# A change to a kernel

A Trainium2 kernel in raw Bass. Each change is traced through the code before it is run; then its result is given, and at the end why.

## The inputs

The reference program's inputs, by name, type and shape:

~~~text
x: float32 [16, 256, 512]
ctx_2048: float32 [16, 256, 512]
L0_attn_ln_gamma: float32 [512]
L0_attn_ln_beta: float32 [512]
L0_attn_W_in: float32 [1536, 512]
L0_attn_b_in: float32 [1536]
L0_attn_short_w: float32 [1536, 3]
L0_attn_short_b: float32 [1536]
L0_attn_k: float32 [512, 1024]
L0_attn_conv_bias: float32 [512]
L0_attn_W_out: float32 [512, 512]
L0_attn_b_out: float32 [512]
L0_xattn_ssm_kernel: float32 [32, 512]
L0_xattn_D: float32 [32]
L0_ffn_w1: float32 [2048, 512]
L0_ffn_w2: float32 [512, 2048]
~~~

## The kernel

This version passes the check below. Parts that the changes do not touch are left out, as marked.

~~~python
from contextlib import ExitStack
import concourse.bass as bass
from concourse import mybir
ALU = mybir.AluOpType
ACT = mybir.ActivationFunctionType
AX_X = mybir.AxisListType.X
F32 = mybir.dt.float32
F16 = mybir.dt.float16
BF16 = mybir.dt.bfloat16
U32 = mybir.dt.uint32
P = 128
T, B, D = 16, 256, 512
DC = D // P
E = 3 * D
EC = E // P
F = 2048
FC = F // P
TAPS = 3
WRAP = 2 * T
G8 = P // T
GROUPS = D // G8
HALF = B // P
QUAD = 4
NQ = T // QUAD
H, HD, L = 32, 8, 512
# ... lines 26 to 31 stand in the diff
TINY = 1e-30
HALF_ONE = 1536.0
LOW_HALF = 12582912.0 + 0x6600
def view(ap, offset, *dims):
    return bass.AP(ap.tensor, ap.offset + offset, [ap.ap[0], *[list(d) for d in dims]])
UNROLL = 4
def hyena_block(nc, w, early, dram):
# ... lines 39 to 41 left out
    X1, V, X0 = range(3)
# ... lines 43 to 48 left out
    PARTS = 4
    with ExitStack() as ctx:
        def sb(name, shape, dt=F32):
            return ctx.enter_context(nc.sbuf_tensor(name, shape, dt))
        def ps(name, shape, dt=F32):
            return ctx.enter_context(nc.psum_tensor(name, shape, dt))
        def sem(name):
            return ctx.enter_context(nc.semaphore(name))
        x_quad = sb("x_quad", [P, 2, QUAD, D])
# ... lines 58 to 62 left out
        conv_all = sb("conv_all", [P, 3, T, P])
        conv = [conv_all[:, n, :, :] for n in range(3)]
        v_tok = sb("v_tok", [P, P * T])
        v_ct = sb("v_ct", [P, T, P])
        y = sb("y", [P, DC, T, P])
        res, res_stored = early["res"], early["res_stored"]
# ... lines 69 to 78 left out
        ones = sb("ones", [P, P])
        sums = sb("sums", [P, 2, PARTS])
        total = sb("total", [P, 2])
        rms = sb("rms", [P, 2])
        wout_raw = view(v_tok[:, :], 0, (D, DC), (1, D))
        vectors = view(w["block_diag"][:, :, :], T * (DC - 1) * P, (D, 4), (1, D))
        gamma_bc, beta_bc = vectors[:, 0, :], vectors[:, 1, :]
        product = [vectors[:, 2, :], vectors[:, 3, :]]
# ... lines 87 to 99 stand in the diff
        x_rstd0 = sem("x_rstd0")
        x_rstd = sem("x_rstd")
        x_normed = sem("x_normed")
        x_turned = sem("x_turned")
# ... lines 104 to 111 left out
        vx_done = sem("vx_done")
        v_stored = sem("v_stored")
        v_loaded = sem("v_loaded")
        c_stored = sem("c_stored")
        c_loaded = sem("c_loaded")
        ch_full = sem("ch_full")
        ch_copied = sem("ch_copied")
        y_done = sem("y_done")
# ... lines 120 to 134 left out
        consts_made = sem("consts_made")
# ... lines 136 to 138 left out
        ssm_stored = sem("ssm_stored")
# ... lines 140 to 149 left out
        w_hi_done = sem("w_hi_done")
# ... lines 151 to 156 stand in the diff
        summed = sem("summed")
        mean_made = sem("mean_made")
        rms_made = sem("rms_made")
# ... lines 160 to 174 stand in the diff
        SCALE_AT = {2: 1, 7: 2, 12: 3}
        WOUT_AT = 2
        def raw_w_in(e):
            return view(x_quad[:, :, :, :], e * D, (1, D)) if e < 2 * QUAD else res[:, e - 2 * QUAD, :]
        FIRST_TURNS = KINDS + DC * NQ + DC + KINDS
# ... lines 180 to 203 left out
        with nc.Block() as block:
            @block.sync
            def _(sp):
# ... lines 207 to 212 left out
                def load_res(R):
                    hf, t = divmod(R, T)
                    if R >= 4:
                        sp.wait_ge(res_stored[R % 4], 16 * (R // 4))
                    sp.dma_start(res[:, R % 4, :], dram["x"][t, b_rows(hf), :]).then_inc(res_loaded[R % 4], 16)
# ... lines 218 to 221 left out
                def regroup(hf, cc):
                    ck = hf * DC + cc
                    vs = dram["v_scratch"]
                    half = T // 2
                    for pr in range(2):
                        if pr == 0 and ck >= 2:
                            sp.wait_ge(v_loaded, 16 * (ck - 1))
                        sp.wait_ge(vx_done, 2 * ck + pr + 1)
                        sp.dma_start(bass.AP(vs.tensor, (ck % 2) * P * T * P + (T - 1 - pr * half) * P, [[T * P, P], [-P, half], [1, P]]),
                                     conv[V][:, pr * half:(pr + 1) * half, :]).then_inc(v_stored, 16)
                    sp.wait_ge(v_stored, 2 * 16 * (ck + 1))
                    if ck >= 1:
                        sp.wait_ge(ch_full, chain_counts(hf, cc))
                    sp.dma_start(v_ct[:, :, :], bass.AP(vs.tensor, (ck % 2) * P * T * P, [[P, P], [G8 * T * P, T], [1, P]])).then_inc(v_loaded, 16)
                def bring_back(hf, cc):
                    cs = dram["c_scratch"]
                    k = hf * DC + cc
                    if k >= 1:
                        sp.wait_ge(c_loaded, 16 * k)
                    sp.wait_ge(ch_copied, 4 * (hf * DC + cc + 1))
                    sp.dma_start(bass.AP(cs.tensor, 0, [[P, P], [G8 * T * P, T], [1, P]]),
                                 v_tok[:, :].rearrange("p (g b) -> p g b", b=P)).then_inc(c_stored, 16)
                    if hf == 0:
                        sp.wait_ge(x_turned, DC * NQ)
                    else:
# ... lines 247 to 271 stand in the diff
                        sp.dma_start(raw_w_in(KINDS * cc + k), dram["W_in"][e * P:(e + 1) * P, :]).then_inc(win_loaded[cc], 16)
                load_w_in(0)
                for src, tile in ((dram["ln_beta"], beta_bc), (dram["ln_gamma"], gamma_bc)):
                    sp.dma_start(tile, bass.AP(src.tensor, 0, [[0, P], [1, D]])).then_inc(gb_loaded, 16)
# ... lines 276 to 312 left out
                load_quad(NQ + 1)
                sp.wait_ge(bd_zeroed, 2)
                fill_blocks(T * (DC - 1), T)
                bring_back(0, 1)
                regroup(0, 2)
# ... lines 318 to 349 stand in the diff
                    hf, q = divmod(Q, NQ)
                    if q == 0:
                        pe.wait_ge(ch_copied, 4 * hf * DC - 3 + dc)
# ... lines 353 to 399 left out
                            last = nc.tensor.matmul(turn_bank[(first + k) % 4][:, i, :], w["block_diag"][:, T * cc + j, :], v_ct[:, j, :],
                                                    start=True, stop=True)
# ... lines 402 to 419 left out
                def turn_w_in(cc):
                    for k in range(KINDS):
# ... lines 422 to 425 left out
                        elif cc >= 2 and k == 0:
                            pe.wait_ge(ch_copied, 4 * (cc - 1))
                        for dc in range(DC):
                            last = nc.tensor.transpose(w_bank(e)[:, dc, :], raw_w_in(e)[:, dc * P:(dc + 1) * P], w["ident"][:, :])
                        last.then_inc(w_turned, 1)
                def turn_w_out():
                    pe.wait_ge(wout_loaded, 16)
                    for j in range(DC):
                        pe.wait_ge(*turn_read(KINDS + DC * NQ + j - 4))
# ... lines 435 to 458 stand in the diff
                turn_quad(1)
                for hf in range(HALF):
                    for s in range(NSLOT):
                        slot(hf, s)
                        if hf == 0:
# ... lines 464 to 466 left out
                            if s == WOUT_AT:
# ... lines 468 to 473 stand in the diff
                                others = [(w_lo_done, KINDS * (cc + 2))] + [(wout_done, DC)] * (cc == 0)
                            elif hf > 0 and cc == 0:
                                quad = NQ * (hf + 1) - 1
                            if hf == 0 and cc == 0:
# ... lines 478 to 499 stand in the diff
                    q = Q % NQ
                    for dc in range(DC):
                        n = DC * Q + dc
                        act.wait_ge(x_turned, n + 1)
                        nc.scalar.copy(x_hi[:, dc, q * 512:(q + 1) * 512], x_bank(n)[:, :, :].rearrange("p t b -> p (t b)")).then_inc(x_hi_done, 1)
                def slot(hf, s):
# ... lines 506 to 509 left out
                    src = slot_bank[n % 2][:, :, :].rearrange("p q n -> p (q n)")
# ... lines 511 to 537 left out
                def scale_w_in(i):
                    act.wait_ge(unscales, i + 1)
                    for e in range(i * KINDS, (i + 1) * KINDS):
                        nc.scalar.activation(raw_w_in(e), raw_w_in(e), ACT.Copy, scale=row_inv[:, e:e + 1]).then_inc(win_scaled, 1)
                def copy_w_in(i):
                    for e in range(i * KINDS, (i + 1) * KINDS):
                        act.wait_ge(w_turned, e + 1)
                        nc.scalar.copy(w["w_hi"][:, :, e * P:(e + 1) * P], w_bank(e)[:, :, :]).then_inc(w_hi_done, 1)
                def copy_w_out():
                    for j in range(DC):
# ... lines 548 to 564 stand in the diff
                        bank = turn_bank[2 * (i % 2) + hh][:, :, :].rearrange("p a b -> p (a b)").bitcast(F16)
                        if i < PARTS:
                            out = view(w["w1_t"], (4 * i + 2 * hh) * P, (P, 2), (F, DC), (1, P))
# ... lines 568 to 574 stand in the diff
                split_hi(1)
                for hf in range(HALF):
                    for s in range(NSLOT):
                        slot(hf, s)
                        if hf == 0:
# ... lines 580 to 586 left out
                            if s in TURN_AT:
# ... lines 588 to 608 stand in the diff
            def _(dve):
# ... lines 610 to 694 left out
                    link(nc.vector.tensor_tensor(w["bias"][:, part], w["bias"][:, part], b_in_col[:, part], ALU.add))
# ... lines 696 to 698 left out
                def split_w_lo(i):
                    for e in range(i * KINDS, (i + 1) * KINDS):
                        dve.wait_ge(w_hi_done, e + 1)
                        nc.vector.tensor_tensor(w["w_lo"][:, :, e * P:(e + 1) * P], w_bank(e)[:, :, :],
                                                w["w_hi"][:, :, e * P:(e + 1) * P], ALU.subtract).then_inc(w_lo_done, 1)
                def long_kernels():
# ... lines 705 to 707 left out
                    link(nc.vector.tensor_copy(k_circle[:, :, T - 1:WRAP - 1], k_raw[:, :, 0:T]))
# ... lines 709 to 731 stand in the diff
                measure_w_in(0)
# ... lines 733 to 742 left out
                for hf in range(HALF):
                    more = hf + 1 < HALF
                    nxt = NQ * (hf + 1)
                    for s in range(NSLOT):
# ... lines 747 to 761 left out
                        elif s in (20, 21):
                            make_y(hf, s // 2 - 8, range(2 * (s % 2), 2 * (s % 2) + 2))
                        if more and s in QUAD_STATS_AT:
# ... lines 765 to 771 stand in the diff
                            norm_quad_stats(nxt + LATE_STATS_AT[t])
                        elif more and t in LATE_NORM_AT:
                            norm_quad(nxt + LATE_NORM_AT[t])
# ... lines 775 to 793 stand in the diff
                    pool.wait_ge(x_agg, QUAD * (Q + 1))
                    nc.gpsimd.tensor_scalar(rstd[:, Q, :], meanvar[:, Q, :, 1], EPS, None, ALU.add).then_inc(x_rstd0, 1)
                    pool.wait_ge(x_rstd0, Q + 1)
                    nc.gpsimd.tensor_tensor(rstd[:, Q, :], rstd[:, Q, :], w["neg_half"][:, 0:QUAD], ALU.pow).then_inc(x_rstd, 1)
                def res_rstd_of(R):
                    i = R % 2
                    pool.wait_ge(res_agg, R + 1)
# ... lines 801 to 804 left out
                    nc.gpsimd.tensor_tensor(r_rstd[:, i:i + 1], r_rstd[:, i:i + 1], w["neg_half"][:, 0:1], ALU.pow).then_inc(res_rstd, 1)
                def gamma_times(i):
                    for e in range(i * KINDS, (i + 1) * KINDS):
                        pool.wait_ge(beta_summed, e + 1)
                        nc.gpsimd.tensor_tensor(raw_w_in(e), raw_w_in(e), gamma_bc, ALU.mult).then_inc(times_gamma, 1)
                nc.gpsimd.memset(w["ident"][:, :], 0.0).then_inc(ident_made, 1)
                pool.wait_ge(ident_made, 1)
                nc.gpsimd.affine_select(out=w["ident"][:, :], in_=w["ident"][:, :], compare_op=ALU.not_equal, fill=1.0,
# ... lines 813 to 825 stand in the diff
                for i in range(1, DC):
                    gamma_times(i)
                pool.wait_ge(times_gamma, EC)
                nc.gpsimd.memset(w["block_diag"][:, T * (DC - 1):, :], 0.0).then_inc(bd_zeroed, 1)
                for hf in range(HALF):
                    more = hf + 1 < HALF
                    nxt = NQ * (hf + 1)
# ... lines 833 to 846 stand in the diff
        self.buf = c % 2
    def back(self, d):
        return Head(self.c - d, self.r)
    def exists(self):
        return self.r is not None or 0 <= self.c < H
    def count(self, per, j):
        v = per * self.c + j
        assert v >= 0
        return v if self.r is None else self.r * (UNROLL * per) + v
    def loads(self):
        v = 16 * (self.c // 2 + 1)
        return v if self.r is None else self.r * (8 * UNROLL) + v
    def index(self, engine):
        return self.c if self.r is None else engine.snap(self.r * UNROLL + self.c)
# ... lines 861 to 866 stand in the diff
def copy_twice(nc, out, bank):
    return nc.scalar.copy(out.rearrange("p n (r i) -> p n r i", r=2), view(bank, 0, (HD, LB * T), (0, 2), (1, HD)))
def near_pairs(nc, k, kx, kv):
    W2 = 2 * HD
    return nc.vector.tensor_tensor(view(kv, 0, (PAIRS, LB * T), (HD, 4), (1, HD)), view(k, 0, (HD, LB * T), (0, 4), (1, HD)),
                                   view(kx, 0, (W2, LB * T), (1, 4), (1, HD)), ALU.mult)
def far_pairs(nc, k, kx, kv):
# ... lines 874 to 880 stand in the diff
            return ctx.enter_context(nc.sbuf_tensor(name, shape, dt))
        def ps(name, shape, dt=F32):
            return ctx.enter_context(nc.psum_tensor(name, shape, dt))
        def sem(name):
# ... lines 885 to 891 stand in the diff
        z_up = sb("z_up", [P, 2, T, 4 * PLANE])
        z_dn = sb("z_dn", [P, 2, T, 4, HD])
# ... lines 894 to 919 left out
        o = sb("o", [P, 2, D])
        o_stats = sb("o_stats", [P, 6])
        o_mv = sb("o_mv", [P, 2])
        o_rstd = sb("o_rstd", [P, 1])
        o_shift = sb("o_shift", [P, 1])
        xq_low = view(xq_f[:, :].bitcast(F16), 0, (2, D))
        hq_low = view(hq_f[:, :].bitcast(F16), 0, (2, F))
        conv_bank = [ps(f"conv_bank{i}", [P, 2, 512]) for i in range(2)]
        back_bank = ps("back_bank", [P, 512])
        ctx_bank = ps("ctx_bank", [P, 512])
# ... lines 930 to 942 stand in the diff
        up2_done = sem("up2_done")
# ... lines 944 to 984 left out
        with nc.Block() as block:
            @block.sync
            def _(sp):
# ... lines 988 to 994 left out
                def load_x1(head):
                    start = load("x1_scratch", x1_tok, head, x1_loaded)
                    if head.c >= 2:
                        sp.wait_ge(x1_turned, head.back(2).count(1, 1))
                    start()
                def load_toep(head):
                    src = toeplitz(dram, head.index(sp))
# ... lines 1002 to 1008 left out
                def store(head):
                    dst = rows("out", head, sp)
                    sp.wait_ge(o_done, head.count(1, 1))
# ... lines 1012 to 1019 stand in the diff
                        load_x1(n.back(-2))
# ... lines 1021 to 1030 left out
            def _(pe):
                def turn_ctx(head):
# ... lines 1033 to 1035 left out
                    for lb in range(LB):
                        last = nc.tensor.transpose(ctx_bank[:, lb * P:(lb + 1) * P], ctx_rev[:, head.buf, lb * P:(lb + 1) * P], w["ident"][:, :])
                    last.then_inc(ctx_turned, 1)
                def turn_x1(head):
                    pe.wait_ge(x1_loaded[head.buf], head.loads())
                    if head.c >= 2:
                        pe.wait_ge(a_steps, head.back(2).count(3, 1))
                    elif head.c == 1:
                        pe.wait_ge(qx_done, 1)
                    for lb in range(LB):
# ... lines 1046 to 1051 stand in the diff
                            pe.wait_ge(kv_done, head.count(1, 1))
                        if tb >= 2:
                            pe.wait_ge(z_done, head.count(4, tb - 1))
                        elif head.c >= 1:
                            pe.wait_ge(z_done, head.back(1).count(4, tb + 3))
                    for sb_ in blocks:
                        for hh in range(2):
                            last = nc.tensor.matmul(view(conv_bank[tb % 2][:, hh, :], 0, (ROW64, T // 2), (1, PAIRS)),
# ... lines 1060 to 1071 left out
                        last = nc.tensor.transpose(back_bank[:, lb * P:(lb + 1) * P], att[:, head.buf, lb, :], w["ident"][:, :])
# ... lines 1073 to 1082 left out
                        last = nc.tensor.transpose(out[:, i * P:(i + 1) * P], hq_low[:, fc * P:(fc + 1) * P], w["ident16"][:, :])
# ... lines 1084 to 1098 left out
                        last = nc.tensor.transpose(out[:, dc * P:(dc + 1) * P], xq_low[:, dc * P:(dc + 1) * P], w["ident16"][:, :])
                    last.then_inc(xq_turned, 1)
                def ffn1(head, k):
# ... lines 1102 to 1113 left out
                    for dc in range(DC):
                        last = nc.tensor.matmul(bank[:, :], xq_t[:, dc, :], w["w1_t"][:, dc, k * 512:(k + 1) * 512],
                                                start=(dc == 0), stop=(dc == DC - 1))
# ... lines 1117 to 1122 stand in the diff
                        ffn1(h2, 0)
# ... lines 1124 to 1128 left out
                    if h2.exists():
                        ffn1(h2, 2)
# ... lines 1131 to 1138 stand in the diff
                        turn_back(h1)
# ... lines 1140 to 1308 left out
                    nc.vector.tensor_scalar(x_unscale[:, head.buf:head.buf + 1], x_step[:, :], w["inv_rms"][:, 0:1], None, ALU.mult).then_inc(xq_steps, 1)
# ... lines 1310 to 1319 left out
                    nc.vector.tensor_scalar(h_unscale[:, head.buf:head.buf + 1], h_step[:, :], w["inv_rms"][:, 1:2], None, ALU.mult).then_inc(hq_steps, 1)
# ... lines 1321 to 1405 left out
                    nc.gpsimd.tensor_tensor(a_rstd[:, :], a_rstd[:, :], w["neg_half"][:, 0:1], ALU.pow).then_inc(a_rstd1, 1)
# ... lines 1407 to 1415 left out
                    nc.gpsimd.tensor_tensor(o_rstd[:, :], o_rstd[:, :], w["neg_half"][:, 0:1], ALU.pow).then_inc(o_rstd1, 1)
# ... lines 1417 to 1434 left out
def build(nc, dram):
    with ExitStack() as ctx:
        def sb(name, shape, dt=F32):
# ... lines 1438 to 1444 stand in the diff
        w["w1_t"] = w["x_hi"][:, :, :]
        w["w2_t"] = w["x_lo"][:, :, :].rearrange("p c (k e) -> p (c k) e", e=D)
        early = {name: view(w["block_diag"][:, :, :], n * 2 * L, *dims) for n, (name, dims) in enumerate((
            ("ctx_tok", ((L, 2), (1, L))),
            ("ctx_rev", ((L, 2), (1, L))),
            ("toep", ((L, 2), (1, L))),
# ... lines 1451 to 1459 stand in the diff
        with ExitStack() as first:
            def sb_first(name, shape, dt=F32):
                return first.enter_context(nc.sbuf_tensor(name, shape, dt))
            w.update({
                "w_hi": sb_first("w_hi", [P, DC, E], F16), "w_lo": sb_first("w_lo", [P, DC, E], F16),
# ... lines 1465 to 1476 left out
def kernel(**inputs):
# ... lines 1478 to 1482 left out
    arrays, dram = {}, {}
    for name, short in _INPUTS.items():
        a = _np.ascontiguousarray(inputs[name])
        arrays[f"in_{short}"] = a
        dram[short] = nc.dram_tensor(f"in_{short}", a.shape, _mybir.dt.from_np(a.dtype), kind="ExternalInput").ap()
    dram["out"] = nc.dram_tensor("out_0", (T, B, D), F32, kind="ExternalOutput").ap()
    dram["k_scratch"] = nc.dram_tensor("k_scratch", (D, WRAP), F32).ap()
    dram["ssm_scratch"] = nc.dram_tensor("ssm_scratch", (H, TOEP), F32).ap()
    dram["c_scratch"] = nc.dram_tensor("c_scratch", (P, T, P), F32).ap()
    dram["v_scratch"] = nc.dram_tensor("v_scratch", (2, P, T, P), F32).ap()
    dram["x1_scratch"] = nc.dram_tensor("x1_scratch", (T, B, D), F32).ap()
# ... lines 1494 to 1496 left out
~~~

## The check

Each version is built for the chip and then run in the instruction-level simulator with its race detector on. The run must end, and the outputs must be finite and agree with the reference within bounds. A version can fail by a data race, a semaphore race, a deadlock, NaN or inf, wrong values, a read of memory that it has not written, or a refusal by the build. The simulator fills memory that was never written with NaN and refuses most reads of bytes that still belong to an earlier tile.

## Change 1, to the kernel above

~~~diff
--- before.py
+++ after.py
@@ -26,6 +26,7 @@
 LB = L // P
 PAIRS = 36
 TOEP = P + L
+ROW64 = 64
 EPS = 1e-5
 ROUND = 12582912.0
 QMAX = 127.0
@@ -87,13 +88,12 @@
         ssm_pad = view(conv_all[0:H, :, :, :], 2 * T * P, (1, TOEP))
         k_raw = view(conv_all[:, :, :, :], 2 * T * P + TOEP, (WRAP, DC), (1, WRAP))
         k_circle = view(conv_all[:, :, :, :], 2 * T * P + TOEP + DC * WRAP, (WRAP, DC), (1, WRAP))
-        part_raw = [view(x_quad[:, :, :, :], 0, (1, F)), view(x_quad[:, :, :, :], F, (1, F)),
-                    *[view(w[name][:, :, :].bitcast(F32), 0, (1, F)) for name in ("w_hi", "w_lo")], view(u[:, :, :], 0, (1, F)),
-                    *[view(conv_all[:, :, :, :], n * F, (1, F)) for n in range(3)]]
-        part_q = [view(v_ct[:, :, :].bitcast(F16), n * F, (1, F)) for n in range(2)]
-        squares = v_tok[:, :]
+        part_raw = [*[view(x_quad[:, :, :, :], n * F, (1, F)) for n in range(2)],
+                    *[view(conv_all[:, :, :, :], n * F, (1, F)) for n in (X1, V)],
+                    *[view(w[name][:, :, :].bitcast(F32), 0, (1, F)) for name in ("w_hi", "w_lo")],
+                    view(u[:, :, :], 0, (1, F)), view(conv_all[:, :, :, :], X0 * F, (1, F))]
+        turn_bank = [ps(f"turn_bank{i}", [P, 4, P]) for i in range(4)]
         slot_bank = [ps(f"slot_bank{i}", [P, 2, 512]) for i in range(2)]
-        turn_bank = [ps(f"turn_bank{i}", [P, 4, P]) for i in range(4)]
         x_loaded = [sem(f"x_loaded{i}") for i in range(HALF * NQ)]
         x_stats = sem("x_stats")
         x_agg = sem("x_agg")
@@ -151,6 +151,7 @@
         w_lo_done = sem("w_lo_done")
         wout_done = sem("wout_done")
         taps_ready = sem("taps_ready")
+        stat_loaded = [sem(f"stat_loaded{i}") for i in range(2)]
         part_loaded = [sem(f"part_loaded{i}") for i in range(2 * PARTS)]
         squared = sem("squared")
         total_made = sem("total_made")
@@ -160,15 +161,16 @@
         inv_made = sem("inv_made")
         clipped = sem("clipped")
         rounded = sem("rounded")
-        ternary = sem("ternary")
         part_turned = sem("part_turned")
         part_done = sem("part_done")
         def quad_buf(Q):
             return y[:, Q, :, :].rearrange("p t b -> p (t b)").rearrange("p (t d) -> p t d", d=D) if Q < NQ else x_quad[:, Q % 2, :, :]
-        TOTAL_AT = {3: 0, 5: 1}
-        RMS_AT = {4: 0, 6: 1}
-        ROUND_AT = {5 + i: i for i in range(2 * PARTS)}
-        PART_AT = {7 + i: i for i in range(2 * PARTS)}
+        SQUARE_AT = {1: 0, 3: 1, 5: 2, 8: 3, 10: 4, 12: 5, 15: 6, 17: 7}
+        TOTAL_AT, SUM_MATRIX_AT, MEAN_AT, INVERSE_AT = 18, 19, 20, 21
+        ROUND_AT = {21: 0, 23: 1}
+        CLIP_AT = {i - 1: i for i in range(2, 2 * PARTS)}
+        PART_AT = {1 + i: i for i in range(2 * PARTS)}
+        CTX_AT, PAIRS_AT = 11, 12
         TURN_AT = {3: 1, 10: 2, 14: 3}
         SUM_AT = {0: 1, 5: 2, 10: 3}
         MEASURE_AT = {1: 1, 6: 2, 11: 3}
@@ -247,25 +249,32 @@
                         sp.wait_ge(out_full, T)
                     sp.wait_ge(c_stored, 16 * (k + 1))
                     sp.dma_start(y[:, cc, :, :], cs).then_inc(c_loaded, 16)
+                def part_source(i):
+                    if i < PARTS:
+                        return dram["w1"].rearrange("(q n p) d -> p q n d", p=P, q=PARTS)[:, i, :, :]
+                    return dram["w2"][(i - PARTS) * P:(i - PARTS + 1) * P, :]
+                def part_target(i, tile):
+                    return tile.rearrange("p (n d) -> p n d", d=D) if i < PARTS else tile
+                def load_stat(i):
+                    if i < 2:
+                        sp.wait_ge(x_turned, DC * (HALF * NQ - 1 + i))
+                    else:
+                        sp.wait_ge(squared, i - 1)
+                    sp.dma_start(part_target(i, part_raw[i % 2]), part_source(i)).then_inc(stat_loaded[i % 2], 16)
                 def load_part(i):
                     if i < 2:
-                        sp.wait_ge(x_turned, DC * (HALF * NQ - 1 + i))
+                        sp.wait_ge(squared, 2 * PARTS - 1 + i)
                     elif i == 2:
+                        sp.wait_ge(vx_done, 2 * HALF * DC)
+                    elif i == 3:
+                        sp.wait_ge(v_stored, 2 * 16 * HALF * DC)
+                    elif i == 4:
                         sp.wait_ge(slot_full, HALF * NSLOT)
-                    elif i == 4:
+                    elif i == 6:
                         sp.wait_ge(conv_done, HALF * NSLOT)
-                    elif i == 5:
-                        sp.wait_ge(vx_done, 2 * HALF * DC)
-                    elif i == 6:
-                        sp.wait_ge(v_stored, 2 * 16 * HALF * DC)
                     elif i == 7:
                         sp.wait_ge(y_done, 4 * HALF * DC)
-                    if i < PARTS:
-                        src = dram["w1"].rearrange("(q n p) d -> p q n d", p=P, q=PARTS)[:, i, :, :]
-                        dst = part_raw[i].rearrange("p (n d) -> p n d", d=D)
-                    else:
-                        src, dst = dram["w2"][(i - PARTS) * P:(i - PARTS + 1) * P, :], part_raw[i]
-                    sp.dma_start(dst, src).then_inc(part_loaded[i], 16)
+                    sp.dma_start(part_target(i, part_raw[i]), part_source(i)).then_inc(part_loaded[i], 16)
                 def load_w_in(cc):
                     for k in range(KINDS):
                         e = k * DC + cc
@@ -318,32 +327,52 @@
                 sp.wait_ge(w_turned, EC)
                 load_res(0)
                 load_res(1)
+                load_res(2)
                 bring_back(0, 2)
                 regroup(0, 3)
                 bring_back(0, 3)
                 for hf in range(HALF):
                     if hf + 1 == HALF:
+                        load_stat(0)
+                        load_stat(1)
+                        regroup(hf, 0)
+                        load_stat(2)
+                        load_stat(3)
+                        load_stat(4)
+                        bring_back(hf, 0)
+                        load_stat(5)
+                        regroup(hf, 1)
+                        load_stat(6)
+                        load_stat(7)
+                        bring_back(hf, 1)
+                        regroup(hf, 2)
                         load_part(0)
                         load_part(1)
-                        for cc in range(DC):
-                            regroup(hf, cc)
-                            bring_back(hf, cc)
-                        for i in range(2, 2 * PARTS - 1):
+                        bring_back(hf, 2)
+                        regroup(hf, 3)
+                        load_part(2)
+                        load_part(3)
+                        bring_back(hf, 3)
+                        for i in range(4, 2 * PARTS - 1):
                             load_part(i)
+                        sp.wait_ge(ch_full, 4 * HALF * DC)
+                        sp.wait_ge(ssm_stored, 16)
+                        for i in range(4):
+                            sp.wait_ge(res_stored[i], 16 * (T // 4))
+                        for h in range(2):
+                            heads = slice(h * HD, (h + 1) * HD)
+                            sp.dma_start(early["ctx_tok"][:, h, :], dram["ctx"][:, heads, :]).then_inc(early["ctx_loaded"][h], 16)
+                            sp.dma_start(early["toep"][:, h, :], toeplitz(dram, h)).then_inc(early["toep_loaded"][h], 16)
+                            sp.dma_start(early["x1_tok"][:, h, :], dram["x1_scratch"][:, heads, :]).then_inc(early["x1_loaded"][h], 16)
                     for t in range(T):
                         R = hf * T + t
-                        if R + 2 < HALF * T:
-                            load_res(R + 2)
+                        if R + 3 < HALF * T:
+                            load_res(R + 3)
                         store_res(R)
                         if hf + 1 < HALF and t in LOAD_QUAD_AT:
                             load_quad(NQ * (hf + 1) + LOAD_QUAD_AT[t])
                         if hf + 1 == HALF and t == 0:
                             load_part(2 * PARTS - 1)
-                            sp.wait_ge(ch_full, 4 * HALF * DC)
-                            sp.wait_ge(ssm_stored, 16)
-                            for h in range(2):
-                                sp.dma_start(early["ctx_tok"][:, h, :], dram["ctx"][:, h * HD:(h + 1) * HD, :]).then_inc(early["ctx_loaded"][h], 16)
-                                sp.dma_start(early["toep"][:, h, :], toeplitz(dram, h)).then_inc(early["toep_loaded"][h], 16)
             @block.tensor
             def _(pe):
                 def free_bank(Q, dc):
@@ -435,24 +464,39 @@
                         for dc in range(DC):
                             last = nc.tensor.transpose(wout_bank(j)[:, dc, :], wout_raw[:, j, dc * P:(dc + 1) * P], w["ident"][:, :])
                         last.then_inc(wout_turned, 1)
-                def sum_matrix(m):
-                    pe.wait_ge(total_made, m + 1)
-                    if m == 0:
-                        pe.wait_ge(consts_made, 2)
-                        pe.wait_ge(y_done, 4 * HALF * DC)
-                    nc.tensor.matmul(turn_bank[0][:, 0, m:m + 1], ones[:, :], total[:, m:m + 1], start=True, stop=True).then_inc(summed, 1)
+                def sum_matrix():
+                    pe.wait_ge(total_made, 1)
+                    pe.wait_ge(consts_made, 2)
+                    pe.wait_ge(ch_copied, 4 * (HALF * DC - 1))
+                    nc.tensor.matmul(turn_bank[0][:, 0, 0:2], ones[:, :], total[:, :], start=True, stop=True).then_inc(summed, 1)
                 def turn_part(i):
-                    pe.wait_ge(ternary, i + 1)
+                    pe.wait_ge(clipped, i + 1)
+                    low = view(part_raw[i].bitcast(F16), 0, (2, F))
                     for hh in range(2):
                         if i >= 2:
                             pe.wait_ge(part_done, 2 * (i - 2) + hh + 1)
-                        if i == 0 and hh == 0:
-                            pe.wait_ge(mean_made, 2)
+                        elif hh == 0:
+                            pe.wait_ge(ch_copied, 4 * HALF * DC)
                         out = turn_bank[2 * (i % 2) + hh][:, :, :].rearrange("p a b -> p (a b)").bitcast(F16)
                         for j in range(FC // 2):
-                            src = part_q[i % 2][:, (hh * FC // 2 + j) * P:(hh * FC // 2 + j + 1) * P]
-                            last = nc.tensor.transpose(out[:, j * P:(j + 1) * P], src, w["ident16"][:, :])
+                            fc = hh * FC // 2 + j
+                            last = nc.tensor.transpose(out[:, j * P:(j + 1) * P], low[:, fc * P:(fc + 1) * P], w["ident16"][:, :])
                         last.then_inc(part_turned, 1)
+                def turn_first_ctx():
+                    pe.wait_ge(early["ctx_reversed"], 1)
+                    pe.wait_ge(part_done, 2 * (2 * PARTS - 2) + 1)
+                    for lb in range(LB):
+                        last = nc.tensor.transpose(turn_bank[0][:, lb, :], early["ctx_rev"][:, 0, lb * P:(lb + 1) * P], w["ident"][:, :])
+                    last.then_inc(early["ctx_turned"], 1)
+                def convolve_first(tb):
+                    if tb == 0:
+                        pe.wait_ge(early["toep_loaded"][0], 16)
+                        pe.wait_ge(early["kv_done"], 1)
+                        pe.wait_ge(part_done, 2 * 2 * PARTS)
+                    for sb_ in range(tb + 1):
+                        for hh in range(2):
+                            last = first_conv(nc, early, turn_bank[2 * tb + hh][:, :, :].rearrange("p a b -> p (a b)"), tb, sb_, hh)
+                    last.then_inc(early["conv_full"], 1)
                 pe.wait_ge(ident_made, 2)
                 turn_w_in(0)
                 turn_quad(0)
@@ -468,6 +512,8 @@
                                 turn_w_out()
                             if s in TURN_AT:
                                 turn_w_in(TURN_AT[s])
+                        if hf + 1 == HALF and s == SUM_MATRIX_AT:
+                            sum_matrix()
                         for cc in pieces_after(s):
                             others, quad = (), None
                             if hf == 0 and cc < DC - 1:
@@ -478,22 +524,21 @@
                                 pe.wait_ge(bd_filled, 16 * G8)
                             if hf == 0 and cc == DC - 1:
                                 pe.wait_ge(bd_filled, 2 * 16 * G8)
+                            elif cc == DC - 1:
+                                pe.wait_ge(mean_made, 1)
                             convolve(hf, cc, others, quad)
                     for t in range(PARTIAL):
                         out_part(hf * T + t, range(DC - 1))
                     for t in range(T):
                         out_part(hf * T + t, range(DC) if t >= PARTIAL else [DC - 1])
-                        if hf + 1 == HALF and t in RMS_AT:
-                            sum_matrix(RMS_AT[t])
                         if hf + 1 == HALF and t in PART_AT:
                             turn_part(PART_AT[t])
+                        if hf + 1 == HALF and t == CTX_AT:
+                            turn_first_ctx()
                         if hf + 1 < HALF and t in QUAD_AT:
                             turn_quad(NQ * (hf + 1) + QUAD_AT[t])
-                pe.wait_ge(early["ctx_reversed"], 1)
-                pe.wait_ge(part_done, 2 * (2 * PARTS - 2) + 1)
-                for lb in range(L // P):
-                    last = nc.tensor.transpose(turn_bank[0][:, lb, :], early["ctx_rev"][:, 0, lb * P:(lb + 1) * P], w["ident"][:, :])
-                last.then_inc(early["ctx_turned"], 1)
+                for tb in range(2):
+                    convolve_first(tb)
             @block.scalar
             def _(act):
                 def split_hi(Q):
@@ -548,17 +593,15 @@
                         act.wait_ge(wout_turned, j + 1)
                         nc.scalar.copy(w["wout_t"][:, :, j * P:(j + 1) * P], wout_bank(j)[:, :, :]).then_inc(wout_done, 1)
                 def square(i):
+                    act.wait_ge(stat_loaded[i % 2], 16 * (i // 2 + 1))
+                    nc.scalar.activation(part_raw[i % 2], part_raw[i % 2], ACT.Square,
+                                         accum_out=sums[:, i // PARTS, i % PARTS:i % PARTS + 1]).then_inc(squared, 1)
+                def round_part(i):
                     act.wait_ge(part_loaded[i], 16)
                     if i == 0:
-                        act.wait_ge(c_stored, 16 * HALF * DC)
-                    else:
-                        act.wait_ge(squared, i)
-                    nc.scalar.activation(squares, part_raw[i], ACT.Square, accum_out=sums[:, i // PARTS, i % PARTS:i % PARTS + 1]).then_inc(squared, 1)
-                def make_ternary(i):
-                    act.wait_ge(rounded, i + 1)
-                    if i >= 2:
-                        act.wait_ge(part_turned, 2 * (i - 1))
-                    nc.scalar.activation(part_q[i % 2], part_raw[i], ACT.Identity, bias=w["minus_round"][:, 0:1]).then_inc(ternary, 1)
+                        act.wait_ge(rms_made, 1)
+                    m = i // PARTS
+                    nc.scalar.activation(part_raw[i], part_raw[i], ACT.Copy, scale=rms[:, m:m + 1], bias=LOW_HALF).then_inc(rounded, 1)
                 def copy_part(i):
                     for hh in range(2):
                         act.wait_ge(part_turned, 2 * i + hh + 1)
@@ -568,7 +611,7 @@
                         else:
                             out = view(w["w2_t"], hh * (FC // 2) * D + (i - PARTS) * P, (D, FC // 2), (1, P))
                         src = view(bank, 0, (DC * P, 2), (P, DC), (1, P)) if i < PARTS else view(bank, 0, (P, FC // 2), (1, P))
-                        nc.scalar.copy(out, src).then_inc(part_done, 1)
+                        nc.scalar.activation(out, src, ACT.Copy, bias=-HALF_ONE).then_inc(part_done, 1)
                 scale_w_in(0)
                 copy_w_in(0)
                 split_hi(0)
@@ -588,21 +631,20 @@
                                 copy_w_in(TURN_AT[s])
                         for cc in pieces_after(s):
                             copy_conv(hf, cc)
+                        if hf + 1 == HALF and s in SQUARE_AT:
+                            square(SQUARE_AT[s])
+                        if hf + 1 == HALF and s in ROUND_AT:
+                            round_part(ROUND_AT[s])
                     if hf + 1 < HALF:
                         for q in range(NQ):
                             split_hi(NQ * (hf + 1) + q)
                 for i in range(2 * PARTS):
-                    square(i)
-                act.wait_ge(consts_made, 3)
-                make_ternary(0)
-                for i in range(2 * PARTS):
-                    if i + 1 < 2 * PARTS:
-                        make_ternary(i + 1)
+                    if i + 2 < 2 * PARTS:
+                        round_part(i + 2)
                     copy_part(i)
-                    if i == PARTS - 1:
-                        for h in range(2):
-                            act.wait_ge(early["ctx_loaded"][h], 16)
-                            reverse_blocks(nc, early, h).then_inc(early["ctx_reversed"], 1)
+                for h in range(2):
+                    act.wait_ge(early["ctx_loaded"][h], 16)
+                    reverse_blocks(nc, early, h).then_inc(early["ctx_reversed"], 1)
                 act.wait_ge(early["ctx_turned"], 1)
                 copy_twice(nc, early["kx"], turn_bank[0][:, :, :].rearrange("p a b -> p (a b)")).then_inc(early["kx_done"], 1)
             @block.vector
@@ -709,23 +751,23 @@
                     nc.vector.tensor_tensor(k_circle[:, :, T - 1], k_circle[:, :, T - 1], conv_bias_col[:, :], ALU.add).then_inc(k_ready, 1)
                     dve.wait_ge(ssm_loaded, 32)
                     nc.vector.tensor_tensor(ssm_pad[:, P:P + 1], ssm_pad[:, P:P + 1], ssm_d_col[:, :], ALU.add).then_inc(ssm_ready, 1)
-                def total_of(m):
-                    dve.wait_ge(squared, PARTS * (m + 1))
-                    nc.vector.tensor_reduce(total[:, m:m + 1], sums[:, m, :], AX_X, ALU.add).then_inc(total_made, 1)
-                def mean_of(m):
-                    dve.wait_ge(summed, m + 1)
-                    nc.vector.tensor_scalar(rms[:, m:m + 1], turn_bank[0][:, 0, m:m + 1], 1.0 / (F * D), EPS, ALU.mult, ALU.max).then_inc(mean_made, 1)
-                    dve.wait_ge(rms_made, m + 1)
-                    nc.vector.reciprocal(w["inv_rms"][:, m:m + 1], rms[:, m:m + 1]).then_inc(inv_made, 1)
-                def round_part(i):
-                    m = i // PARTS
-                    if i % PARTS == 0:
-                        dve.wait_ge(rms_made, m + 1)
-                    dve.wait_ge(part_loaded[i], 16)
-                    dve.wait_ge(squared, i + 1)
-                    nc.vector.tensor_scalar(part_raw[i], part_raw[i], rms[:, m:m + 1], 1.0, ALU.mult, ALU.min).then_inc(clipped, 1)
-                    dve.wait_ge(clipped, i + 1)
-                    nc.vector.tensor_scalar(part_raw[i], part_raw[i], -1.0, ROUND, ALU.max, ALU.add).then_inc(rounded, 1)
+                def total_of():
+                    dve.wait_ge(squared, 2 * PARTS)
+                    nc.vector.tensor_reduce(total[:, :], sums[:, :, :], AX_X, ALU.add).then_inc(total_made, 1)
+                def mean_of():
+                    dve.wait_ge(summed, 1)
+                    nc.vector.tensor_scalar(rms[:, :], turn_bank[0][:, 0, 0:2], 1.0 / (F * D), EPS, ALU.mult, ALU.max).then_inc(mean_made, 1)
+                def inverse_of():
+                    dve.wait_ge(rms_made, 1)
+                    nc.vector.reciprocal(w["inv_rms"][:, :], rms[:, :]).then_inc(inv_made, 1)
+                def clip_part(i):
+                    dve.wait_ge(rounded, i + 1)
+                    nc.vector.tensor_scalar(part_raw[i], part_raw[i], LOW_HALF - 1.0, LOW_HALF + 1.0, ALU.max, ALU.min).then_inc(clipped, 1)
+                def first_pairs():
+                    dve.wait_ge(early["kx_done"], 1)
+                    turned = turn_bank[0][:, :, :].rearrange("p a b -> p (a b)")
+                    far_pairs(nc, turned, early["kx"], early["kv"])
+                    near_pairs(nc, turned, early["kx"], early["kv"]).then_inc(early["kv_done"], 1)
                 nc.vector.memset(u[:, 0:TAPS - 1, :], 0.0).then_inc(u_zeroed, 1)
                 sum_beta(0)
                 norm_quad_stats(0)
@@ -765,7 +807,17 @@
                             norm_quad_stats(nxt + QUAD_STATS_AT[s])
                         if more and s in QUAD_NORM_AT:
                             norm_quad(nxt + QUAD_NORM_AT[s])
+                        if not more and s == TOTAL_AT:
+                            total_of()
+                        if not more and s == MEAN_AT:
+                            mean_of()
+                        if not more and s == INVERSE_AT:
+                            inverse_of()
+                        if not more and s == 22:
+                            clip_part(0)
                     make_y(hf, DC - 1, range(4))
+                    if not more:
+                        clip_part(1)
                     for t in range(T):
                         R = hf * T + t
                         if more and t in LATE_STATS_AT:
@@ -775,19 +827,13 @@
                         res_stat(R)
                         if t >= 1:
                             res_norm(R - 1)
-                        if not more and t in TOTAL_AT:
-                            total_of(TOTAL_AT[t])
-                        if not more and t in RMS_AT:
-                            mean_of(RMS_AT[t])
-                        if not more and t in ROUND_AT:
-                            round_part(ROUND_AT[t])
+                        if not more and t in CLIP_AT:
+                            clip_part(CLIP_AT[t])
+                        if not more and t == PAIRS_AT:
+                            first_pairs()
                         if more and t in QUAD_AT:
                             split_lo(nxt + QUAD_AT[t])
                     res_norm(hf * T + T - 1)
-                dve.wait_ge(early["kx_done"], 1)
-                turned = turn_bank[0][:, :, :].rearrange("p a b -> p (a b)")
-                far_pairs(nc, turned, early["kx"], early["kv"])
-                near_pairs(nc, turned, early["kx"], early["kv"]).then_inc(early["kv_done"], 1)
             @block.gpsimd
             def _(pool):
                 def quad_rstd(Q):
@@ -813,13 +859,12 @@
                                         base=0, pattern=[[-1, P]], channel_multiplier=1).then_inc(ident_made, 1)
                 nc.gpsimd.memset(w["neg_half"][:, :], -0.5).then_inc(consts_made, 1)
                 nc.gpsimd.memset(ones[:, :], 1.0).then_inc(consts_made, 1)
-                nc.gpsimd.memset(w["minus_round"][:, :], -ROUND).then_inc(consts_made, 1)
                 nc.gpsimd.memset(ssm_pad[:, 0:P], 0.0).then_inc(pads_made, 1)
                 nc.gpsimd.memset(k_circle[:, :, WRAP - 1:WRAP], 0.0).then_inc(pads_made, 1)
                 pool.wait_ge(ident_made, 2)
                 nc.gpsimd.tensor_copy(w["ident16"][:, :], w["ident"][:, :]).then_inc(ident_made, 1)
                 gamma_times(0)
-                pool.wait_ge(consts_made, 3)
+                pool.wait_ge(consts_made, 2)
                 for Q in range(NQ):
                     quad_rstd(Q)
                 nc.gpsimd.memset(w["block_diag"][:, 0:T * (DC - 1), :], 0.0).then_inc(bd_zeroed, 1)
@@ -833,14 +878,13 @@
                     if more:
                         quad_rstd(nxt)
                         quad_rstd(nxt + 1)
+                    else:
+                        pool.wait_ge(mean_made, 1)
+                        nc.gpsimd.tensor_tensor(rms[:, :], rms[:, :], w["neg_half"][:, 0:2], ALU.pow).then_inc(rms_made, 1)
                     for t in range(T):
                         if more and t in LATE_STATS_AT:
                             quad_rstd(nxt + LATE_STATS_AT[t])
                         res_rstd_of(hf * T + t)
-                        if not more and t in RMS_AT:
-                            m = RMS_AT[t]
-                            pool.wait_ge(mean_made, m + 1)
-                            nc.gpsimd.tensor_tensor(rms[:, m:m + 1], rms[:, m:m + 1], w["neg_half"][:, 0:1], ALU.pow).then_inc(rms_made, 1)
 class Head:
     def __init__(self, c, r=None):
         self.c, self.r = c, r
@@ -861,6 +905,10 @@
 def toeplitz(dram, h):
     src = dram["ssm_scratch"]
     return bass.AP(src.tensor, h * TOEP + 1, [[1, P], [1, L]])
+def first_conv(nc, early, bank, tb, sb_, hh):
+    half = T // 2
+    return nc.tensor.matmul(view(bank, 0, (ROW64, half), (1, PAIRS)), early["toep"][:, 0, (tb - sb_) * P:(tb - sb_ + 1) * P],
+                            early["kv"][:, sb_ * T + hh * half:sb_ * T + (hh + 1) * half, :], start=(sb_ == 0), stop=(sb_ == tb))
 def reverse_blocks(nc, early, buf):
     ctx, rev = (early[name][:, buf, :].rearrange("p (n l) -> p n l", l=P) for name in ("ctx_tok", "ctx_rev"))
     return nc.scalar.copy(rev, ctx[:, :, ::-1])
@@ -874,7 +922,6 @@
     return nc.vector.tensor_tensor(view(kv, 4 * HD, (PAIRS, LB * T), (1, 4)), view(k, 0, (HD, LB * T), (1, 4)),
                                    view(kx, 4, (2 * HD, LB * T), (1, 4)), ALU.mult)
 def heads_block(nc, w, early, dram):
-    ROW64 = 64
     PLANE = 12
     with ExitStack() as ctx:
         def sb(name, shape, dt=F32):
@@ -885,7 +932,7 @@
             return ctx.enter_context(nc.semaphore(name))
         ctx_tok, toep, kx = early["ctx_tok"], early["toep"], early["kx"]
         ctx_rev = early["ctx_rev"]
-        x1_tok = sb("x1_tok", [P, 2, L])
+        x1_tok = early["x1_tok"]
         x1_res = sb("x1_res", [P, 2, L])
         qx = sb("qx", [P, 2, LB * T, 2 * HD])
         kv = [early["kv"], sb("kv", [P, LB * T, PAIRS])[:, :, :]]
@@ -930,13 +977,13 @@
         hq_bank = ps("hq_bank", [P, 512])
         ff_bank = ps("ff_bank", [P, 512])
         ctx_loaded, toep_loaded = early["ctx_loaded"], early["toep_loaded"]
-        x1_loaded = [sem(f"x1_loaded{i}") for i in range(2)]
+        x1_loaded = early["x1_loaded"]
         x1r_loaded = [sem(f"x1r_loaded{i}") for i in range(2)]
         stored = [sem(f"stored{i}") for i in range(2)]
         ctx_reversed, ctx_turned, kx_done, kv_done = (early[name] for name in ("ctx_reversed", "ctx_turned", "kx_done", "kv_done"))
         x1_turned = sem("x1_turned")
         qx_done = sem("qx_done")
-        conv_full = sem("conv_full")
+        conv_full = early["conv_full"]
         z_zeroed = sem("z_zeroed")
         eps_made = sem("eps_made")
         z_done = sem("z_done")
@@ -1012,8 +1059,6 @@
                     sp.dma_start(dst, o[:, head.buf, :]).then_inc(stored[head.buf], 16)
                 for i in range(4):
                     sp.wait_ge(early["res_stored"][i], 16 * (HALF * T // 4))
-                load_x1(Head(0))
-                load_x1(Head(1))
                 def body(n):
                     if n.back(-2).exists():
                         load_ctx(n.back(-2))
@@ -1046,6 +1091,8 @@
                         last = nc.tensor.transpose(back_bank[:, lb * P:(lb + 1) * P], x1_tok[:, head.buf, lb * P:(lb + 1) * P], w["ident"][:, :])
                     last.then_inc(x1_turned, 1)
                 def convolve(head, tb, blocks):
+                    if head.c == 0 and tb < 2:
+                        return
                     if blocks[0] == 0:
                         if tb == 0:
                             pe.wait_ge(toep_loaded[head.buf], head.loads())
@@ -1117,6 +1164,8 @@
                     last.then_inc(ff1_full, 1)
                 def body(n):
                     h1, h2 = n.back(1), n.back(2)
+                    if n.c == 0:
+                        turn_x1(n)
                     if n.exists():
                         convolve(n, 0, [0])
                     if h2.exists():
@@ -1131,8 +1180,6 @@
                         ffn1(h2, 3)
                     if n.exists():
                         convolve(n, 1, [1])
-                    if n.c == 0:
-                        turn_x1(n)
                     if n.exists():
                         convolve(n, 2, [0])
                     if h1.exists():
@@ -1438,7 +1485,7 @@
             return ctx.enter_context(nc.sbuf_tensor(name, shape, dt))
         w = {
             "ident": sb("ident", [P, P]), "ident16": sb("ident16", [P, P], F16), "neg_half": sb("neg_half", [P, QUAD]),
-            "inv_rms": sb("inv_rms", [P, 2]), "minus_round": sb("minus_round", [P, 1]),
+            "inv_rms": sb("inv_rms", [P, 2]),
             "block_diag": sb("block_diag", [P, GROUPS, P]),
             "x_hi": sb("x_hi", [P, DC, T * P], F16), "x_lo": sb("x_lo", [P, DC, T * P], F16),
         }
@@ -1451,9 +1498,10 @@
             ("kx", ((2 * HD, LB * T), (1, 2 * HD))),
             ("kv", ((PAIRS, LB * T), (1, PAIRS))),
         ))}
-        for name in ("ctx_reversed", "ctx_turned", "kx_done", "kv_done"):
+        early["x1_tok"] = view(w["block_diag"][:, :, :], 4 * 2 * L + LB * T * PAIRS, (L, 2), (1, L))
+        for name in ("ctx_reversed", "ctx_turned", "kx_done", "kv_done", "conv_full"):
             early[name] = ctx.enter_context(nc.semaphore(name))
-        for name in ("ctx_loaded", "toep_loaded"):
+        for name in ("ctx_loaded", "toep_loaded", "x1_loaded"):
             early[name] = [ctx.enter_context(nc.semaphore(f"{name}{i}")) for i in range(2)]
         early["res"] = sb("res", [P, 4, D])
         early["res_stored"] = [ctx.enter_context(nc.semaphore(f"res_stored{i}")) for i in range(4)]
~~~

### Trace

1. Hunks in diff order.
   - `ROW64` becomes a module constant.
   - `part_raw` is reordered: 0-1 x_quad, 2-3 conv X1 and V, 4-5 w_hi and w_lo, 6 u, 7 conv X0. `part_q` and `squares` go. `turn_bank` is allocated before `slot_bank`.
   - `stat_loaded[2]` is added, `ternary` goes, and the slot tables change.
   - SP: `load_stat`, new `load_part` waits, a three-deep `load_res`, early ctx/toep/x1 loads.
   - PE: one `sum_matrix`, `turn_part` on the low halves, `turn_first_ctx`, `convolve_first`.
   - ACT: `square`, `round_part`, `copy_part` with a bias. DVE: total, mean, inverse, clip, pairs. Pool: one pow; `minus_round` goes.
   - Heads: `x1_tok`, `x1_loaded` and `conv_full` become early. Head 0 skips tb 0 and 1, and its `turn_x1` moves up.

2. Does the stat pipeline overwrite unread data? `load_stat(i)` waits `squared >= i-1`, so load 2 follows square 0 and load 7 follows square 5; each shares its half of x_quad. `square(i)` waits `16*(i//2+1)`: 16, 16, 32, 32, up to 64, with one DMA in flight per semaphore. `load_part(0)` needs squared 7 (square 6, the last even one) and `load_part(1)` needs 8. The first loads need x_turned 28 and 32, meaning quads 6 and 7 have left x_quad. Closed.

3. Can SP and ACT block each other in half 1? Square 2 (slot 5) needs `load_stat(2)`, which needs square 0. `load_stat(5)` sits behind `bring_back(1,0)`, which needs ch_copied 20; square 5 is at slot 12. `pieces_after` is left out, but `turn_w_in(2)` at slot 10 waits ch_copied 4 on the same PE queue, so piece 0 comes before slot 10. Likewise `turn_w_in(3)` at slot 14 waits 8, so piece 1 comes before 14. `load_stat(6)` and `(7)` sit behind `regroup(1,1)`, needed by piece 1, so they precede squares 6 and 7 at slots 15 and 17. `load_part(0)` and `(1)` wait on squares at 15 and 17, before `bring_back(1,2)`, which feeds `make_y` at slot 20. No cycle.

4. The rms chain: total (DVE 18) needs squared 8; `sum_matrix` (PE 19) needs total_made and ch_copied 28; mean (DVE 20); Pool pow; inverse (21); `round_part(0)` (ACT 21).
   Is piece 2 issued before PE slot 19? Its place is unseen. Pieces 0 and 1 fall before slots 10 and 14 and piece 3 must fit within the slot loop, so at about six slots a channel block piece 2 likely falls at or before slot 18. ACT runs its slot 21 before the wait, and DVE slot 20 needs nothing later from ACT.
   Bank use: `turn_bank[0]` is drained (28 copies), written, read by mean, and rewritten by `convolve(1,3)` only after `mean_made`. The matmul's [P,2] output meets the reduced [P,2] total. Closed, with the piece position inferred.

5. Arithmetic. LOW_HALF has bits 0x4B406600; its low half 0x6600 is 1536 in fp16 with step 1. Scale plus bias rounds to an integer in fp32; clipping to LOW_HALF±1 leaves 1535, 1536 or 1537, and the bias -1536 gives -1, 0 or 1 exactly. Rounding before clipping gives the same ternary as clipping before rounding. 0x6600 is even, so ties keep their parity. The transposes read step-2 fp16 and write contiguous even runs to PSUM, the form in which each element lands at its own address by the Trainium skill's PSUM page.

6. Part buffers. Part 2 overwrites X1 after vx_done 16; part 3 overwrites V after v_stored 256; parts 4 and 5 follow slot_full 48; 6 follows conv_done; 7 follows y_done 32. Each condition matches its buffer's last reader. w_hi holds 3072 words, and F is 2048.

7. Tail loop. ACT runs round i+2, then copy i; DVE clips part t+1 at t; PE turns part t-1 at t. At t=6 DVE waits rounded 8, which follows copy 4, which needs `turn_part(4)` at PE t=5. That turn needs clipped 5, from DVE t=3, and DVE's own res_stat at t=6 already required PE to be past it. `part_loaded[7]` follows `store_res(16)`, which needs `res_norm(16)` at DVE t=1, before clip 2. That clip needs only round 2, loaded before the t loop. No cycle. Banks: turn i waits `part_done` 2(i-2)+hh+1; the first two wait ch_copied 32.

8. `load_res(R+3)` waits for store R-1, issued one iteration earlier. Loads 0 to 2 follow `w_turned` EC, so raw weights in res are finished with. Closed.

9. Early x1. Offset 4*1024+64*36 = 6400, end 7424, within 8192 and past kv's end. ch_full 32 ends every block_diag read. The source rows are heads 0 and 1, batch 0-15, all in half 0; `res_stored` at 64 on all four semaphores covers stores 0-15, and no half-1 store has been issued. One DMA of 16 per `x1_loaded` matches `loads()` for heads 0 and 1, replacing the two removed `load_x1` calls.

10. First context: PE t=11 waits part_done 13, the bank-0 copy of part 6, and ctx_reversed, which ACT raises after copy 7 (turned at t=8). Then ctx_turned, kx_done, DVE t=12 pairs, kv_done. `convolve_first` waits kv_done, toep and part_done 16, so all four banks are free and DVE has finished with bank 0. Each hh has its own bank, so the `start` flags do not clear each other; the increment on the last matmul covers both, since the skill's TensorE page says matmuls complete in program order.

11. Does conv_bank hold what was written as turn_bank? Four one-bank tensors first give banks 0-3; heads allocates two two-bank conv_banks first among its printed ps calls. 2*tb+hh equals conv_bank[tb][:, hh]. These are raw addresses, and the reader has conv_full, now 1 then 2. The views match: stride 64, 36 columns, 288 per matmul. Could the skip also catch a loop iteration with c 0? `back(2).count` would assert on a negative value there, so loop heads start higher.

12. `turn_x1` for head 0 moves ahead of skipped work and still waits `x1_loaded`. Whether unseen lines still use `minus_round` or wait consts_made 3 cannot be read; every printed use is removed. SBUF shrinks.

13. No fault was found. The riskiest access is the heads block reading PSUM written as turn_bank; the swapped allocation order and the early conv_full close it. The residual risk is the hidden slot positions. A pass is forecast.

Verdict before the run: it passes the check (chance of passing: 82 in 100).

### Result

The version read memory that it had not written, or went out of bounds.

~~~text
RuntimeError: Attempt to read data for psum tensor conv_bank0 (id: 7) accessed memory that's potentially conflicting with
  - turn_bank0 (line 55, 
~~~

## Trying a fix

The message is a read through `conv_bank0`, the tensor of `heads_block`, of PSUM bytes that the simulator still attributes to `turn_bank0`. It is cut after "line 55,"; that line and id 7 only identify tensors. In the change, `convolve_first` writes `turn_bank[2 * tb + hh]` and raises `conv_full`, then `convolve` in the heads block returns for head 0 with `tb < 2`. So no write through `conv_bank` precedes head 0's first read. Step 11 of the trace matched addresses, 2*tb+hh against bank and half, but two tensors at one address do not share written contents in this check. A repair can give writer and reader one tensor that outlives both blocks. Allocating it in `build` keeps the early convolution; dropping the skip in `convolve` would undo it. `x1_tok`, `toep` and `kv` already share `block_diag`.

~~~diff
--- before.py
+++ after.py
@@ -93,5 +93,5 @@
                     *[view(w[name][:, :, :].bitcast(F32), 0, (1, F)) for name in ("w_hi", "w_lo")],
                     view(u[:, :, :], 0, (1, F)), view(conv_all[:, :, :, :], X0 * F, (1, F))]
-        turn_bank = [ps(f"turn_bank{i}", [P, 4, P]) for i in range(4)]
+        turn_bank = [view(early["conv_bank"][i // 2][:, :, :], (i % 2) * 4 * P, (P, 4), (1, P)) for i in range(4)]
         slot_bank = [ps(f"slot_bank{i}", [P, 2, 512]) for i in range(2)]
         x_loaded = [sem(f"x_loaded{i}") for i in range(HALF * NQ)]
@@ -972,5 +972,5 @@
         xq_low = view(xq_f[:, :].bitcast(F16), 0, (2, D))
         hq_low = view(hq_f[:, :].bitcast(F16), 0, (2, F))
-        conv_bank = [ps(f"conv_bank{i}", [P, 2, 512]) for i in range(2)]
+        conv_bank = early["conv_bank"]
         back_bank = ps("back_bank", [P, 512])
         ctx_bank = ps("ctx_bank", [P, 512])
@@ -1505,4 +1505,5 @@
             early[name] = [ctx.enter_context(nc.semaphore(f"{name}{i}")) for i in range(2)]
         early["res"] = sb("res", [P, 4, D])
+        early["conv_bank"] = [ctx.enter_context(nc.psum_tensor(f"conv_bank{i}", [P, 2, 512], F32)) for i in range(2)]
         early["res_stored"] = [ctx.enter_context(nc.semaphore(f"res_stored{i}")) for i in range(4)]
         with ExitStack() as first:
~~~

The early matmuls and head 0's reader now use the same two tensors, so the ownership conflict cannot arise. `turn_bank[i]` becomes a one-bank view with the old shape. PSUM stays at four shared banks plus four of `slot_bank`. The printed uses slice, rearrange or bitcast, which views such as `part_raw` already allow at nonzero offsets. The risks are a left-out line that needs a tensor handle, and a later fault in the heads block that this read hid. Chance of passing: 82 in 100.

The patched version passed the check.

The pass confirms that one allocation for the early writer and the later reader satisfies the check. It does not show a different program: the patched version, not run on a chip, likely issues the same instructions to the same addresses, so only ownership is settled and the patch likely does no more than quiet the check. No overlap and no part of the change is given up. The hunks were tested together. No other PSUM data crosses the two blocks in the printed lines.

## Why change 1 failed

The rule comes from the check printed above: most reads of bytes that still belong to an earlier tile are refused, whatever their address. Before the change `convolve` wrote `conv_bank` itself for every head, so the heads block filled what it read.

On a chip, likely only the checker objects: if the layouts coincide, as the message's overlap suggests, `conv_full` follows the matmuls and the reader finds the intended sums. That is not run; the reading lines are left out.

The trace in hindsight. Step 11 asked exactly the right question, "Does conv_bank hold what was written as turn_bank?", and closed it with "These are raw addresses, and the reader has conv_full". It took equal addresses and a semaphore to be enough, although the printed code showed two `ps` calls on two stacks and the check's text spoke of ownership. Step 13 named this access as the riskiest and repeated the same closing reason. The patched version keeps the semaphore and the early matmuls and changes only which tensors they name.

Step 7 is loose: it says that DVE's `res_stat` at t=6 "already required PE to be past" `turn_part(4)`, issued at PE t=5. The lines of `res_stat` are left out, so that order was not shown.

To carry over. When a change lets one block write on-chip memory that a later block reads through a separately allocated tensor, check that writer and reader use the same allocation; for most reads, matching addresses and a semaphore do not satisfy a check that tracks which tensor owns the bytes.
